# A change to a kernel

A Trainium2 kernel in raw Bass. Each change is traced through the code before it is run; then its result is given, and at the end why.

## The inputs

From the reference program:

~~~python
kernel_name = 'mk_hybrid_d1_jaxref_r8_591ad9'
~~~

The reference program's inputs, by name, type and shape:

~~~text
L0_attn_a_hidden_states: float32 [8, 512, 128]
L0_attn_a_ln_weight: float32 [128]
L0_attn_a_ln_bias: float32 [128]
L0_attn_a_k_weight: float32 [512, 128]
L0_attn_a_q_weight: float32 [512, 128]
L0_attn_a_bias: float32 [128]
L0_attn_b_w_qkv: float32 [384, 128]
L0_attn_b_w_out: float32 [128, 128]
L0_ffn_gate_w: float32 [128, 8]
L0_ffn_gate_b: float32 [8]
L0_ffn_w1: float32 [8, 128, 512]
L0_ffn_b1: float32 [8, 512]
L0_ffn_w2: float32 [8, 512, 128]
L0_ffn_b2: float32 [8, 128]
L0_ffn_ws1: float32 [128, 512]
L0_ffn_bs1: float32 [512]
L0_ffn_ws2: float32 [512, 128]
L0_ffn_bs2: float32 [128]
~~~

## The kernel

This version passes the check below. Parts that the changes do not touch are left out, as marked.

~~~python
from contextlib import ExitStack
import numpy as np
import concourse.bass as bass
from concourse import mybir
ALU = mybir.AluOpType
ACT = mybir.ActivationFunctionType
F32 = mybir.dt.float32
F16 = mybir.dt.float16
BF16 = mybir.dt.bfloat16
U32 = mybir.dt.uint32
I32 = mybir.dt.int32
AX = mybir.AxisListType
RMAX = bass.bass_isa.ReduceOp.max
P = 128
LN_EPS = 1e-5
HEADS, HEAD_DIM = 16, 8
E = 8
TPG = 4
# ... lines 19 to 25 stand in the diff
def wait(engine, semaphore, value):
    if isinstance(value, int) and value <= 0:
        return
    engine.wait_ge(semaphore, value)
def settle(engine, passed):
    engine.sem_inc(passed, 1)
def steps(engine, count, unroll, parts, table=None):
    most = max(lag for lag, _ in parts)
    first = unroll * (1 + -(-max(0, most - 1) // unroll)) if unroll > 2 else 2 * -(-(most + 1) // 2)
    loops = max(0, (count - first) // unroll)
    def straight(s):
        for lag, part in parts:
            u = s - lag
            if 0 <= u < count:
                part(u, u // unroll, u % unroll, *(table(u, 1) if table else ()))
    if loops < 2:
        for s in range(count + most):
            straight(s)
        return
    for s in range(first):
        straight(s)
    with engine.Fori(0, loops) as i:
        if table:
            known = table(i * unroll + (first - most), unroll + most)
        for k in range(unroll):
            for lag, part in parts:
                c = (k - lag) % unroll
                h = i + (first + k - lag - c) // unroll
                part(h * unroll + c, h, c, *([known[k - lag + most]] if table else ()))
    for s in range(first + loops * unroll, count + most):
        straight(s)
def build(nc, x_in, ln_w, ln_b, k_w, q_w, a_bias, w_qkv, w_out, gate_w, gate_b,
          w1, b1, w2, b2, ws1, bs1, ws2, bs2, out):
    B, S, D = x_in.shape
    NG = B * S // GT
    NT = NG * TPG
    TOK = NT * P
    assert D == P and S == GT
    REGION = TOK + RU
    UNITS = (2 * TOK + E * (RU - 1)) // RU
    UNITS = -(-UNITS // 4) * 4
    SPARE = UNITS - 2 * TOK // RU
    PADS = E + SPARE
    NA = 2 * NG
    WE = (E + 1) * HB * P
    routed = nc.dram_tensor("routed_rows", [E * REGION + SPARE * RU, ROW], F16).ap()
    results = nc.dram_tensor("expert_results", [2 * TOK + PADS * RU, D], F32).ap()
    ctx = ExitStack()
    with ctx:
        def sb(name, shape, dt=F32):
            return ctx.enter_context(nc.sbuf_tensor(name, shape, dt))
        def sem(name):
            return ctx.enter_context(nc.semaphore(name))
        X = sb("X", [P, NT, D])
        big = sb("big", [P, NA * 1024])
        w1_stage = big[:, 0:WE]
        w2_stage = big[:, WE:2 * WE]
# ... lines 83 to 92 left out
        W1H, W1L = sb("W1H", [P, WE], F16), sb("W1L", [P, WE], F16)
        W2H, W2L = sb("W2H", [P, WE], F16), sb("W2L", [P, WE], F16)
        KW, KT, QW = sb("KW", [P, HB, D]), sb("KT", [P, HB * P]), sb("QW", [P, HB, D])
        WQKV, WQKVT = sb("WQKV", [P, 3, D]), sb("WQKVT", [P, 3 * D])
        WO, WOT = sb("WO", [P, D]), sb("WOT", [P, D])
        GWT, GB = sb("GWT", [P, E]), sb("GB", [P, E])
        GS = sb("GS", [P, 2, E], F16)
# ... lines 100 to 105 left out
        onesb, before = sb("onesb", [P, P], BF16), sb("before", [P, P], BF16)
# ... lines 107 to 109 left out
        unit_no = sb("unit_no", [P, UNITS])
        iota_i = sb("iota_i", [P, UNITS], I32)
        dest = sb("dest", [P, NT, 2], I32)
        halfneg, quarter, tiny = sb("halfneg", [P, 1]), sb("quarter", [P, 1]), sb("tiny", [P, 1])
        amax, amaxr = sb("amax", [P, 4]), sb("amaxr", [P, 4])
# ... lines 115 to 120 stand in the diff
        RS, VA, VB, EST = (sb(n, [P, NT]) for n in ("RS", "VA", "VB", "EST"))
        PB = sb("PB", [P, 2, HB, GT])
        quarters = PB[:].rearrange("p r b t -> p (r b t)")
        XN = quarters[:, 0:2 * GT].rearrange("p (r t d) -> p r t d", r=2, t=TPG)
# ... lines 125 to 133 left out
        XHL = carve([2 * TPG * ROW]).bitcast(F16).rearrange("p (r t c n) -> p r t c n", r=2, t=TPG, c=2)
        HF = SC
        pad_rows = carve([PADS * RS_TILES * ROW // 2]).bitcast(F16).rearrange("p (e r n) -> p e r n",
# ... lines 137 to 141 left out
        CBS, CT = carve([2, TPG, E + 1]), carve([2, TPG, P])[0:E + 1]
        SLQ = sb("SLQ", [P, 2, TPG, 2], U32)
        GW = sb("GW", [P, NT, 2])
        CB = sb("CB", [P, NT, E + 1])
        DD, TH = sb("DD", [P, NT]), sb("TH", [P, NT])
        IXF, SLF = sb("IXF", [P, NT, 2]), sb("SLF", [P, NT, 2])
# ... lines 148 to 154 left out
        UW, UB = sb("UW", [P, UNITS], I32), sb("UB", [P, UNITS], I32)
        routing_at = carved[0]
        LG, MX = carve([NT, E]), carve([NT, 8])
        IX = carve([NT, 8]).bitcast(U32)
        OH, CB2, EX, PLACE = carve([2, NT, E]), carve([2, NT, E]), carve([E, NT]), carve([NT, E])
        SLT = CB2
        assert carved[0] <= NA * 1024, carved[0]
        carved[0] = routing_at
        XG = carve([4 * ROW]).bitcast(F16).rearrange("p (u r n) -> p u r n", u=4, r=RS_TILES)
# ... lines 164 to 169 stand in the diff
        QF, KF = carve([2, GT]), carve([2, TPG, D])
        QP, KP = carve([2, GT]), carve([2, TPG, D])
        QM, KM = YSQ, RN
        VF = carve([2, TPG, D + 1])
# ... lines 174 to 176 left out
        OT = carve([2, GT])
        assert carved[0] <= NA * 1024, carved[0]
        PA = [ctx.enter_context(nc.psum_tensor(f"PA{i}", [P, 1024], F32)) for i in range(2)]
        PBk = [ctx.enter_context(nc.psum_tensor(f"PB{i}", [P, 512], F32)) for i in range(2)]
        PC = [ctx.enter_context(nc.psum_tensor(f"PC{i}", [P, 512], F32)) for i in range(2)]
        a_read = [sem(f"a_read{i}") for i in range(2)]
        b_read = [sem(f"b_read{i}") for i in range(2)]
        c_read = [sem(f"c_read{i}") for i in range(2)]
# ... lines 185 to 190 left out
        for layer in range(2):
            if layer:
                USES.append(("linear", (3 * per, 3 * per), (2 * per, 2 * per), (2 * per, 2 * per)))
            USES += [(f"gate{layer}", (0, 0), (per, per), (per, per)),
                     (f"route{layer}", (0, 0), (0, 0), (1, 1)),
                     (f"shared{layer}", (NA // 2, NA // 2), (per, per), (per, per)),
                     (f"routed{layer}", (half_units,) * 2, (half_units,) * 2, (half_units,) * 2)]
# ... lines 198 to 201 left out
                    return n
                n += rings["ABC".index(ring)][slot]
            raise ValueError(part)
# ... lines 205 to 211 stand in the diff
            s_ready u_ready r_ready c_ready w_ready v_ready z_ready
            at_ready sq_ready p3_ready s6_ready p9_ready o_ready ss_ready rx_ready
            xh_ready xl_ready xt_ready gate_ready route_step pm_ready counts_ready places_ready
            gap_ready th_ready routed_out_ready rows_ready
            cbs_ready cbt_ready scattered0 scattered1 h1_ready hh_ready hl_ready y_ready
            table_step table_ready pads_made pads_stored
            xg_loaded0 xg_loaded1 xg_loaded2 xg_loaded3 tr_ready rh_ready rhh_ready
            rhl_ready ro_ready dst_ready result_stored0 result_stored1 result_stored2
            result_stored3 yg_loaded0 yg_loaded1 x_moe1 x_moe
            l_xt l_q_ready l_kv_ready l_qe l_ke l_qf l_kf l_vf
            l_state l_kvm l_out l_nrm l_rnr l_ot l_fin ones_made stored""".split()
        s = {n: sem(n) for n in names}
        ROUTE_STEPS = 2 * NT + 13
# ... lines 225 to 229 left out
        scattered = [s[f"scattered{i}"] for i in range(2)]
# ... lines 231 to 234 left out
        def table_values(engine_type, table, stride):
            def values(u, n):
                _, found = nc.values_load_multi_w_load_instructions(
                    table[0:1, bass.ds(u, n)], [engine_type], min_val=0, max_val=(E - 1) * stride,
# ... lines 239 to 244 stand in the diff
            sp.dma_start(X[:, 0:NT // 2, :], x_view[:, 0:NT // 2, :]).then_inc(s["x_loaded"], 16)
            sp.dma_start(X[:, NT // 2:NT, :], x_view[:, NT // 2:NT, :]).then_inc(s["x_loaded"], 16)
            sp.dma_start(KW[:], k_w.rearrange("(b p) d -> p b d", p=P)).then_inc(s["kw_loaded"], 16)
            small = [(LNW[:], ln_w.unsqueeze(1)), (LNB[:], ln_b.unsqueeze(1)),
# ... lines 249 to 254 left out
            for dst, src in small:
                sp.dma_start(dst, src).then_inc(s["small_loaded"], 16)
# ... lines 257 to 259 left out
            sp.dma_start(w1_stage[:, E * HB * P:WE], ws1).then_inc(s["w1_loaded"], 16)
            sp.dma_start(w2_stage[:, 0:E * HB * P].rearrange("p (e h d) -> p e h d", e=E, h=HB),
                         w2.rearrange("e (h p) d -> p e h d", p=P)).then_inc(s["w2_loaded"], 16)
            sp.dma_start(w2_stage[:, E * HB * P:WE].rearrange("p (h d) -> p h d", h=HB),
                         ws2.rearrange("(h p) d -> p h d", p=P)).then_inc(s["w2_loaded"], 16)
            for layer in range(2):
                sp.wait_ge(s["table_ready"], layer + 1)
                sp.wait_ge(s["pads_made"], 2)
                for e in range(E):
                    row = sp.value_load(PADI[0:1, e:e + 1], min_val=0, max_val=E * REGION - RU)
                    sp.dma_start(routed[bass.ds(row, RU), :].rearrange("(r p) n -> p r n", p=P),
                                 pad_rows[:, e, :, :]).then_inc(s["pads_stored"], 16)
                if layer == 0:
                    for t in range(SPARE):
                        r0 = E * REGION + t * RU
                        sp.dma_start(routed[r0:r0 + RU, :].rearrange("(r p) n -> p r n", p=P),
                                     pad_rows[:, E + t, :, :]).then_inc(s["pads_stored"], 16)
                sp.wait_ge(s["pads_stored"], 16 * (E * (layer + 1) + SPARE))
                for k in range(2):
# ... lines 279 to 285 stand in the diff
                                 routed[bass.ds(row, RU), :].rearrange("(r p) n -> p r n", p=P)).then_inc(xg_loaded[k], 16)
                steps(sp, UNITS, 4, [(0, load_rows)])
                for k in range(4):
                    sp.wait_ge(result_stored[k], 16 * RS_TILES * (UNITS // 4) * (layer + 1))
                def load_results(g, h, k):
                    wait(sp, s["x_moe"], layer * NG + g - 1)
                    sp.dma_start(YG[:, k, :].rearrange("p (t c) -> p t c", t=TPG),
                                 results_view[:, bass.ds(g * TPG, TPG), :]).then_inc(yg_loaded[k], 16)
                steps(sp, NG, 2, [(0, load_results)])
            def store(g, h, k):
                sp.wait_ge(s["x_moe"], NG + 1 + g)
                sp.dma_start(out_view[:, bass.ds(g * TPG, TPG), :],
                             X[:, bass.ds(g * TPG, TPG), :]).then_inc(s["stored"], 16)
            steps(sp, NG, 2, [(0, store)])
            sp.wait_ge(s["stored"], 16 * NG)
        @block.gpsimd
        def _(pool):
            made = [0]
            def const(ins):
                made[0] += 1
                ins.then_inc(s["consts_made"], 1)
# ... lines 307 to 332 left out
            const(pool.iota(iota_i[:], pattern=[[1, UNITS]], base=0, channel_multiplier=0))
            const(pool.tensor_copy(unit_no[:], iota_i[:]))
            const(pool.iota(dest[:], pattern=[[2 * P, NT], [1, 2]], base=0, channel_multiplier=2))
# ... lines 336 to 338 left out
                return pool.tensor_tensor(out=dst, in0=src, in1=halfneg[:].to_broadcast([P, n]), op=ALU.pow)
            pool.wait_ge(s["k_squares"], HB)
# ... lines 341 to 347 stand in the diff
                pool.tensor_tensor(out=X[:, bass.ds(g * TPG, TPG), :], in0=X[:, bass.ds(g * TPG, TPG), :],
                                   in1=ABIAS[:].unsqueeze(1).to_broadcast([P, TPG, D]),
                                   op=ALU.add).then_inc(s["bias_added"], 1)
            pool.wait_ge(s["small_loaded"], 16 * 12)
            steps(pool, NG, 2, [(0, add_bias)])
            def square(n, h, k):
# ... lines 354 to 360 stand in the diff
                pool.tensor_tensor(out=SC[:, k, :], in0=RR[:, k, :], in1=RR[:, k, :],
                                   op=ALU.mult).then_inc(s["s6_ready"], 1)
            def x_scale(n, h, k):
# ... lines 364 to 367 left out
                wait(pool, c_read[slot], used("C", "value", slot) + h)
# ... lines 369 to 372 left out
                power(RX[:, slot, :], RX[:, slot, :], TPG).then_inc(s["rx_ready"], 1)
            steps(pool, NA, 4, [(1, sixth), (4, x_scale)])
# ... lines 375 to 381 stand in the diff
                if layer:
                    pool.wait_ge(s["x_moe"], 1)
                    pool.memset(VF[:, :, :, D:D + 1], 1.0).then_inc(s["ones_made"], 1)
                def scatter(n, h, k):
# ... lines 386 to 392 stand in the diff
                            pool.indirect_dma_start(
                                routed, bass.IndirectOffsetOnAxis(ap=SLQ[:, slot, t, c:c + 1], axis=0),
                                XHL[:, slot, t, c, :], None).then_inc(scattered[slot], 16)
                steps(pool, NA, 4, [(0, scatter)])
# ... lines 397 to 403 stand in the diff
                            results, bass.IndirectOffsetOnAxis(ap=DST[:, k, r:r + 1], axis=0),
                            YT[:, k, r, :], None).then_inc(result_stored[k], 16)
                steps(pool, UNITS, 4, [(0, store_results)])
        @block.scalar
        def _(act):
# ... lines 409 to 423 left out
            def query_norm(g, h, k):
                act.wait_ge(s["norm_a"], g + 1)
                wait(act, s["qt_a"], g - 1)
                act.activation(RN[:, k, :], PC[k][:], ACT.Abs_reciprocal_sqrt,
                               bias=tiny[:]).then_inc(c_read[k], 1)
            act.wait_ge(s["consts_made"], CONSTS)
            root(1)
            root(2)
# ... lines 432 to 440 stand in the diff
                wait(act, s["z_ready"], n - 3)
                settle(act, s["act_passed"])
                act.activation(RR[:, k, :], u, ACT.Abs_reciprocal_sqrt, scale=-1.0,
                               bias=1.0).then_inc(s["r_ready"], 1)
            def half_angle(n, h, k):
                act.wait_ge(s["c_ready"], n + 1)
                act.activation(RR[:, k, :], RR[:, k, :], ACT.Square, scale=-1.0,
# ... lines 448 to 474 left out
            for layer in range(2):
                if layer:
# ... lines 477 to 490 left out
                    def lin_turn_out(g, h, k):
                        act.wait_ge(s["l_ot"], g + 1)
                        wait(act, s["l_fin"], g - 1)
                        act.activation(OT[:, k, :], PA[k][:, 0:GT], ACT.Copy).then_inc(a_read[k], 1)
                    def lin_turn_x(g, h, k):
                        act.wait_ge(s["l_xt"], g + 1)
                        wait(act, s["l_kv_ready"], g - 1)
                        act.activation(XTF[:, k, :], PBk[k][:], ACT.Copy).then_inc(b_read[k], 1)
                    steps(act, NG, 2, [(1, lin_exp), (0, lin_turn_x), (2, lin_turn_out)])
                def hi_part(g, h, k):
# ... lines 501 to 503 left out
                    act.activation(XR[:, bass.ds(g * TPG, TPG), 0:D], XNG[:, k, :, :], ACT.Copy,
                                   scale=X_SCALE).then_inc(s["xh_ready"], 1)
                def turn(g, h, k):
                    n = layer * NG + g
                    act.wait_ge(s["xt_ready"], n + 1)
                    act.activation(XT[:, bass.ds(g, 1), :, :].rearrange("p a c t -> p (a c t)"),
                                   PBk[k][:].bitcast(F16), ACT.Copy).then_inc(b_read[k], 1)
# ... lines 511 to 517 stand in the diff
                steps(act, NG, 2, [(0, hi_part), (1, turn)])
                act.wait_ge(s["gap_ready"], layer + 1)
                act.activation(TH[:], DD[:], ACT.Tanh, scale=0.5).then_inc(s["th_ready"], 1)
                def gates_slot(n, h, k):
# ... lines 522 to 525 left out
                    act.activation(CBS[:, slot, :, :], CB[:, bass.ds(g * TPG, TPG), :],
                                   ACT.Copy).then_inc(s["cbs_ready"], 1)
                def turn_gates(n, h, k):
# ... lines 529 to 533 left out
                    act.activation(CT[:, slot, :, :].rearrange("p t c -> p (t c)"),
                                   PBk[slot][0:E + 1, :], ACT.Copy).then_inc(b_read[slot], 1)
                def shared_gelu(n, h, k):
# ... lines 537 to 539 left out
                    for b in range(2):
                        col = E * HB + 2 * (k % 2) + b
                        ins = act.activation(HF[:, k, b * GT:(b + 1) * GT], PA[k % 2][:, b * GT:(b + 1) * GT],
                                             ACT.Gelu, scale=INV1, bias=B1T[:, col:col + 1])
                    ins.then_inc(a_read[k % 2], 1)
                wait(act, s["hl_ready"], layer * NA)
                wait(act, s["rhl_ready"], layer * UNITS)
                act.wait_ge(s["routed_out_ready"], layer + 1)
                steps(act, NA, 4, [(0, shared_gelu), (1, turn_gates), (0, gates_slot)])
                def routed_gelu(u, h, k, b1_at):
                    m = layer * UNITS + u
                    act.wait_ge(s["rh_ready"], m + 1)
                    wait(act, s["rhl_ready"], m - 3)
                    settle(act, s["act_passed"])
                    for b in range(HB):
                        ins = act.activation(HF[:, k, b * RU:(b + 1) * RU], PA[k % 2][:, b * RU:(b + 1) * RU],
                                             ACT.Gelu, scale=INV1, bias=B1T[:, bass.ds(b1_at + b, 1)])
                    ins.then_inc(a_read[k % 2], 1)
                def routed_out(u, h, k, _):
# ... lines 559 to 567 stand in the diff
                      table_values(mybir.EngineType.Activation, UB, HB))
        @block.tensor
        def _(pe):
            pe.wait_ge(s["consts_made"], CONSTS)
            pe.wait_ge(s["k_normed"], HB)
            for b in range(HB):
                last = pe.transpose(PBk[0][:, b * P:(b + 1) * P], KW[:, b, :], ident[:])
            last.then_inc(s["setup_t"], 1)
# ... lines 576 to 580 left out
            pe.transpose(PC[0][:, 0:nb], B1R[:], ident[0:nb, 0:nb]).then_inc(s["setup_t"], 1)
            def query_turn(g, h, k):
                pe.wait_ge(s["xn_done"], TPG * (g + 1))
                wait(pe, b_read[k], used("B", "query", k) + h)
                for t in range(TPG):
                    last = pe.transpose(PBk[k][:, t * P:(t + 1) * P], XN[:, k, t, :], ident[:])
                last.then_inc(s["yt_a"], 1)
# ... lines 588 to 592 left out
            def score(n, h, k):
# ... lines 594 to 596 left out
                for b in range(2):
                    blk = 2 * (k % 2) + b
                    last = pe.matmul(PA[k % 2][:, b * GT:(b + 1) * GT], KT[:, blk * P:(blk + 1) * P],
# ... lines 600 to 603 left out
            def value(n, h, k):
# ... lines 605 to 609 left out
                for t in range(TPG):
                    for b in range(HB):
                        last = pe.matmul(PC[slot][:, t * D:(t + 1) * D], PB[:, slot, b, t * P:(t + 1) * P],
# ... lines 613 to 615 left out
            for layer in range(2):
                if layer:
                    part = "linear"
                    def lin_qkv(g, h, k):
# ... lines 620 to 623 left out
                        for t in range(TPG):
                            last = pe.matmul(PA[k][:, t * 2 * D:(t + 1) * 2 * D],
                                             XTF[:, k, t * P:(t + 1) * P], WQKVT[:, D:3 * D])
                        last.then_inc(s["l_kv_ready"], 1)
                    def lin_state(g, h, k):
# ... lines 629 to 631 left out
                        for t in range(TPG):
                            last = pe.matmul(PBk[k][:, 0:D + 1], KF[:, k, t, :], VF[:, k, t, :],
                                             start=(t == 0), stop=(t == TPG - 1))
                        last.then_inc(s["l_state"], 1)
                    def lin_out(g, h, k):
# ... lines 637 to 639 left out
                        for t in range(TPG):
                            last = pe.matmul(PA[k][:, t * 256:t * 256 + D + HEADS],
                                             QF[:, k, t * P:(t + 1) * P], KVM[:, k, :])
                        last.then_inc(s["l_out"], 1)
                    def lin_turn_out(g, h, k):
                        pe.wait_ge(a_read[k], read("A", part, k, 3 * h + 1))
                        for t in range(TPG):
                            last = pe.transpose(PA[k][:, t * P:(t + 1) * P], OB2[:, k, t, :], ident[:])
                        last.then_inc(s["l_ot"], 1)
                    def lin_turn_x(g, h, k):
                        pe.wait_ge(s["xn_done"], 2 * NT + TPG * (g + 1))
                        wait(pe, b_read[k], used("B", part, k) + 2 * h)
                        for t in range(TPG):
                            last = pe.transpose(PBk[k][:, t * P:(t + 1) * P], XN[:, k, t, :], ident[:])
                        last.then_inc(s["l_xt"], 1)
                    def lin_project(g, h, k):
                        pe.wait_ge(a_read[k], read("A", part, k, 3 * h + 2))
                        wait(pe, c_read[k], used("C", part, k) + 2 * h + 1)
                        for t in range(TPG):
                            last = pe.matmul(PC[k][:, t * D:(t + 1) * D], OT[:, k, t * P:(t + 1) * P], WOT[:])
# ... lines 660 to 664 left out
                def turn(g, h, k):
# ... lines 666 to 669 left out
                    for c in range(2):
                        for t in range(TPG):
                            o = c * GT + t * P
                            last = pe.transpose(t16[:, o:o + P],
# ... lines 674 to 676 left out
                def gate(g, h, k):
                    pe.wait_ge(b_read[k], read("B", gp, k, h))
                    wait(pe, c_read[k], used("C", gp, k) + h)
                    for t in range(TPG):
                        for i, (c, w) in enumerate(((0, 0), (0, 1), (1, 0), (1, 1))):
                            x = XT[:, bass.ds(g, 1), c, t * P:(t + 1) * P].rearrange("p a t -> p (a t)")
                            last = pe.matmul(PC[k][:, t * E:(t + 1) * E], x, GS[:, w, :],
# ... lines 684 to 695 left out
                def shared_up(n, h, k):
                    g, m = 2 * h + k // 2, layer * NA + n
                    wait(pe, a_read[k % 2], used("A", sp_, k % 2) + 2 * h + k // 2)
                    for b in range(2):
# ... lines 700 to 704 left out
                        last = pe.matmul(o, W1L[:, c:c + P], xh, start=False, stop=True)
                    last.then_inc(s["h1_ready"], 1)
                def gate_turn(n, h, k):
# ... lines 708 to 712 left out
                    for t in range(TPG):
                        last = pe.transpose(PBk[slot][0:E + 1, t * P:(t + 1) * P], CBS[:, slot, t, :], ident[:])
                    last.then_inc(s["cbt_ready"], 1)
                def shared_down(n, h, k):
# ... lines 717 to 720 left out
                    wait(pe, c_read[slot], used("C", sp_, slot) + h)
                    pe.wait_ge(b_read[slot], read("B", sp_, slot, h))
                    for t in range(TPG):
                        o = PC[slot][:, t * D:(t + 1) * D]
                        for b in range(HB):
                            c = (E * HB + b) * P
                            hh, hl = HH[:, slot, b, t * P:(t + 1) * P], HL[:, slot, b, t * P:(t + 1) * P]
                            pe.matmul(o, hh, W2H[:, c:c + P], start=(b == 0), stop=False)
                            pe.matmul(o, hh, W2L[:, c:c + P], start=False, stop=False)
# ... lines 730 to 736 stand in the diff
                def routed_turn(u, h, k, _):
                    pe.wait_ge(xg_loaded[k], 16 * (layer * (UNITS // 4) + h + 1))
                    wait(pe, b_read[k % 2], used("B", rp, k % 2) + 2 * h + k // 2)
                    t16 = PBk[k % 2][:, 0:RU].bitcast(F16)
                    for c in range(2):
                        for r in range(RS_TILES):
                            o = c * RU + r * P
                            last = pe.transpose(t16[:, o:o + P], XG[:, k, r, c * P:(c + 1) * P], identh[:])
                    last.then_inc(s["tr_ready"], 1)
                def routed_up(u, h, k, w_at):
# ... lines 747 to 749 left out
                    for b in range(HB):
# ... lines 751 to 754 left out
                        last = pe.matmul(o, W1L[:, at], xh, start=False, stop=True)
                    last.then_inc(s["rh_ready"], 1)
                def routed_down(u, h, k, w_at):
# ... lines 758 to 760 left out
                    for r in range(RS_TILES):
                        o = PC[k % 2][:, r * D:(r + 1) * D]
                        for b in range(HB):
# ... lines 764 to 768 left out
                            last = pe.matmul(o, hh, W2L[:, at], start=False, stop=(b == HB - 1))
# ... lines 770 to 774 left out
        def _(dve):
            xg = lambda g: bass.ds(g * TPG, TPG)
# ... lines 777 to 820 left out
            def normalise_a(g, h, k):
# ... lines 822 to 824 left out
            def query(g, h, k):
                dve.wait_ge(c_read[k], read("C", "query", k, h))
# ... lines 827 to 839 left out
            dve.tensor_copy(B1T[:], PC[0][:, 0:(E + 1) * HB]).then_inc(c_read[0], 1)
            dve.wait_ge(s["x_loaded"], 32)
# ... lines 842 to 854 stand in the diff
            dve.tensor_reduce(amax[:, 3:4], B1T[:], AX.X, ALU.max,
                              apply_absolute_value=True).then_inc(s["amax_made"], 1)
            dve.wait_ge(s["amax_reduced"], 1)
            made = [0]
            def scale(ins):
                made[0] += 1
                ins.then_inc(s["scales_made"], 1)
                dve.wait_ge(s["scales_made"], made[0])
# ... lines 863 to 867 left out
            scale(dve.tensor_scalar(scl[:, 0:3], scl[:, 0:3], 2.0 ** 14, None, ALU.mult))
            scale(dve.tensor_scalar(SH, SH, 2.0 ** 15, None, ALU.mult))
            scale(dve.tensor_scalar(INV1, scl[:, 8:9], 2.0 ** -14 / X_SCALE, None, ALU.mult))
            scale(dve.tensor_scalar(INVG, scl[:, 10:11], 2.0 ** -14 / X_SCALE, None, ALU.mult))
            scale(dve.scalar_tensor_tensor(INV2, scl[:, 9:10], 2.0 ** -29, bound, ALU.mult, ALU.mult))
            scale(dve.tensor_tensor(SB, S2, SH, ALU.mult))
            assert made[0] == SCALE_STEPS
            dve.tensor_scalar(B2A[:], B2A[:], SB[0:E + 1], None, ALU.mult).then_inc(s["bias_scaled"], 1)
            dve.tensor_scalar(GS[:, 0, :], GWT[:], SG, None, ALU.mult).then_inc(s["gate_split"], 1)
# ... lines 877 to 889 stand in the diff
                dve.tensor_scalar(SC[:, k, :], PA[k % 2][:], 1.0 - 1e-6, -1.0 + 1e-6, ALU.min,
                                  ALU.max).then_inc(a_read[k % 2], 1)
            def cosine(n, h, k):
                dve.wait_ge(s["r_ready"], n + 1)
                dve.scalar_tensor_tensor(RR[:, k, :], big[:, bass.ds(n * 1024, 1024)], 1.0, RR[:, k, :], ALU.subtract,
                                         ALU.mult).then_inc(s["c_ready"], 1)
            def tangent(n, h, k):
                dve.wait_ge(s["v_ready"], n + 1)
                dve.tensor_tensor(big[:, bass.ds(n * 1024, 1024)], SC[:, k, :], RR[:, k, :],
# ... lines 899 to 910 left out
            def add_values(n, h, k):
# ... lines 912 to 916 left out
                for t in range(TPG):
                    row = X[:, bass.ds(g * TPG + t, 1), :].rearrange("p a d -> p (a d)")
                    last = dve.scalar_tensor_tensor(row, PC[slot][:, t * D:(t + 1) * D],
# ... lines 920 to 926 left out
            for layer in range(2):
# ... lines 928 to 993 left out
                def routing():
# ... lines 995 to 1026 left out
                    dve.tensor_tensor(PLACE, PC[1][:, 0:NT * E].rearrange("p (t e) -> p t e", t=NT),
                                      EX.rearrange("p e t -> p t e"), ALU.add).then_inc(c_read[1], 1)
                    for k in range(2):
                        dve.wait_ge(c_read[k], read("C", rt, k, 0))
                    step(*[dve.tensor_tensor(SLT[:, c, :, :], PLACE, OH[:, c, :, :], ALU.mult)
                           for c in range(2)])
                    for c in range(2):
                        ins = dve.tensor_reduce(SLF[:, :, c], SLT[:, c, :, :], AX.X, ALU.add)
                        if c == 0:
                            step(ins)
                    ins.then_inc(s["routed_out_ready"], 1)
# ... lines 1038 to 1040 left out
                def rows(n, h, k):
                    if k % 2:
                        return
                    g, slot = 2 * h + k // 2, k // 2
                    wait(dve, scattered[slot], 16 * 2 * TPG * (layer * per + h))
# ... lines 1046 to 1053 stand in the diff
                    dve.wait_ge(a_read[k % 2], read("A", sp_, k % 2, 2 * h + k // 2))
                    g = 2 * h + k // 2
                    wait(dve, s["y_ready"], layer * NG + g - 1)
                    b = slice(2 * (k % 2), 2 * (k % 2) + 2)
# ... lines 1058 to 1060 left out
                    dve.scalar_tensor_tensor(HL[:, slot, b, :], hf, SH, HH[:, slot, b, :], ALU.mult,
                                             ALU.subtract).then_inc(s["hl_ready"], 1)
                def shared_add(n, h, k):
# ... lines 1064 to 1067 left out
                    dve.scalar_tensor_tensor(X[:, xg(g), :], PC[slot][:].rearrange("p (t d) -> p t d", t=TPG),
                                             INV2, X[:, xg(g), :], ALU.mult, ALU.add).then_inc(c_read[slot], 1)
# ... lines 1070 to 1104 left out
                wait(dve, s["rhl_ready"], layer * UNITS)
                table()
                steps(dve, NA, 4, [(3, shared_add), (0, later_rows), (0, shared_split)])
                def routed_copy(u, h, k):
                    m = layer * UNITS + u
                    dve.wait_ge(s["tr_ready"], m + 1)
                    wait(dve, s["rh_ready"], m - 1)
                    dve.tensor_copy(XT2[:, k % 2, :, :].rearrange("p c t -> p (c t)"),
                                    PBk[k % 2][:, 0:RU].bitcast(F16)).then_inc(b_read[k % 2], 1)
                def routed_dest(u, h, k):
# ... lines 1115 to 1121 stand in the diff
                    wait(dve, s["ro_ready"], m - 1)
                    dve.tensor_scalar(HHF[:, k % 2, 0:HB * RU], HF[:, k, 0:HB * RU], SH, None,
                                      ALU.mult).then_inc(s["rhh_ready"], 1)
                    dve.wait_ge(s["rhh_ready"], m + 1)
                    dve.scalar_tensor_tensor(HLF[:, k % 2, 0:HB * RU], HF[:, k, 0:HB * RU], SH, HHF[:, k % 2, 0:HB * RU],
                                             ALU.mult, ALU.subtract).then_inc(s["rhl_ready"], 1)
                steps(dve, UNITS, 4, [(0, routed_copy), (2, routed_split), (2, routed_dest)])
                def combine(g, h, k):
# ... lines 1130 to 1145 stand in the diff
                    def bn_combined(g, h, k):
                        dve.wait_ge(s["x_moe"], g + 1)
                        settle(dve, s["dve_passed"])
                        bn(2, g)
                    steps(dve, NG, 2, [(0, combine), (1, bn_combined)])
# ... lines 1151 to 1170 left out
~~~

## The check

Each version is built for the chip and then run in the instruction-level simulator with its race detector on. The run must end, and the outputs must be finite and agree with the reference within bounds. A version can fail by a data race, a semaphore race, a deadlock, NaN or inf, wrong values, a read of memory that it has not written, or a refusal by the build. The simulator fills memory that was never written with NaN and refuses most reads of bytes that still belong to an earlier tile.

## Change 1, to the kernel above

~~~diff
--- before.py
+++ after.py
@@ -19,7 +19,8 @@
 GT = TPG * P
 HB = 4
 X_SCALE = 1024.0
-ROW = 2 * P + 2
+ROW = 2 * P + 4
+AT_DEST, AT_GATE = 2 * P, 2 * P + 2
 QUARTER_PI = float(np.pi / 4)
 RS_TILES = 2
 RU = RS_TILES * P
@@ -115,6 +116,7 @@
         scl = sb("scl", [P, 12])
         S1, S2, SG, SH = (scl[:, i:i + 1] for i in range(4))
         INV1, INV2, INVG, SB = (scl[:, i:i + 1] for i in range(4, 8))
+        peaks = sb("peaks", [P, 2, NG])
         kss, krs = sb("kss", [P, HB]), sb("krs", [P, HB])
         BN = sb("BN", [P, NT, 6])
         MEAN, VAR = sb("MEAN", [P, NT]), sb("VAR", [P, NT])
@@ -164,6 +166,7 @@
         XT2 = carve([2 * RU]).bitcast(F16).rearrange("p (u c t) -> p u c t", u=2, c=2)
         YT = carve([4, RS_TILES, D])
         DST = sb("DST", [P, 4, RS_TILES], U32)
+        GI = sb("GI", [P, 4, RS_TILES])
         YG = RR[:, 0:2, :]
         assert carved[0] <= NA * 1024, carved[0]
         carved[0] = parts_at
@@ -205,7 +208,7 @@
         def read(ring, part, slot, n):
             return used(ring, part, slot) + n + 1
         names = """x_loaded kw_loaded small_loaded w1_loaded w2_loaded consts_made
-            scales_made amax_made amax_reduced gate_split bias_scaled w_hi w_split
+            scales_made peak_made amax_made amax_reduced gate_split bias_scaled w_hi w_split
             k_squares k_prepared k_rs k_normed setup_t wot_copied pool_passed act_passed dve_passed
             bn_done stat_step var_ready root_ready xn_done
             yt_a ysq_a norm_a qt_a bias_added
@@ -239,6 +242,12 @@
                     skip_runtime_bounds_check_because="the table's experts are clamped")
                 return found
             return values
+        def lo_parts(engine, pieces):
+            for n, lo, hi, stage, scale, c in pieces:
+                part_ = slice(c * WE // 2, (c + 1) * WE // 2)
+                engine.wait_ge(s["w_hi"], n)
+                engine.scalar_tensor_tensor(lo[:, part_], stage[:, part_], scale, hi[:, part_], ALU.mult,
+                                            ALU.subtract).then_inc(s["w_split"], 1)
         block = ctx.enter_context(nc.Block())
         @block.sync
         def _(sp):
@@ -279,7 +288,7 @@
                     sp.wait_ge(scattered[k], 16 * NT * (layer + 1))
                 def load_rows(u, h, k):
                     wait(sp, s["tr_ready"], layer * UNITS + u - 3)
-                    wait(sp, s["dst_ready"], layer * UNITS + u - 3)
+                    wait(sp, s["dst_ready"], 2 * (layer * UNITS + u - 3))
                     row = sp.value_load(URI[0:1, bass.ds(u, 1)], min_val=0,
                                         max_val=E * REGION + (SPARE - 1) * RU)
                     sp.dma_start(XG[:, k, :, :],
@@ -341,7 +350,7 @@
             pool.tensor_scalar(kss[:], kss[:], 1e-24, None, ALU.max).then_inc(s["k_prepared"], 1)
             pool.wait_ge(s["k_prepared"], 1)
             power(krs[:], kss[:], HB).then_inc(s["k_rs"], 1)
-            pool.wait_ge(s["amax_made"], 4)
+            pool.wait_ge(s["amax_made"], 3)
             pool.partition_all_reduce(amaxr[:], amax[:], P, RMAX).then_inc(s["amax_reduced"], 1)
             def add_bias(g, h, k):
                 pool.wait_ge(s["xn_done"], TPG * (g + 1))
@@ -354,7 +363,8 @@
                 pool.wait_ge(a_read[k % 2], read("A", "score", k % 2, 2 * h + k // 2))
                 pool.tensor_tensor(out=big[:, bass.ds(n * 1024, 1024)], in0=SC[:, k, :], in1=SC[:, k, :],
                                    op=ALU.mult).then_inc(s["u_ready"], 1)
-            pool.wait_ge(s["w_split"], 2)
+            lo_parts(pool, ((3, W2L, W2H, w2_stage, S2, 0),))
+            pool.wait_ge(s["w_split"], 4)
             steps(pool, NA, 4, [(0, square)])
             def sixth(n, h, k):
                 pool.wait_ge(s["p3_ready"], n + 1)
@@ -375,7 +385,7 @@
             pool.wait_ge(s["at_ready"], NA)
             pool.memset(pad_rows[:], 0.0).then_inc(s["pads_made"], 1)
             pool.wait_ge(s["pads_made"], 1)
-            pool.iota(pad_rows[:, :, :, 2 * P:ROW].bitcast(I32),
+            pool.iota(pad_rows[:, :, :, AT_DEST:AT_GATE].bitcast(I32),
                       pattern=[[RU, PADS], [P, RS_TILES], [0, 1]], base=2 * TOK,
                       channel_multiplier=1).then_inc(s["pads_made"], 1)
             for layer in range(2):
@@ -386,7 +396,7 @@
                     if k % 2:
                         return
                     slot = k // 2
-                    pool.wait_ge(s["rows_ready"], 3 * (layer * NG + 2 * h + k // 2 + 1))
+                    pool.wait_ge(s["rows_ready"], 4 * (layer * NG + 2 * h + k // 2 + 1))
                     settle(pool, s["pool_passed"])
                     for t in range(TPG):
                         for c in range(2):
@@ -397,7 +407,7 @@
                 def store_results(u, h, k):
                     n = layer * UNITS + u
                     pool.wait_ge(c_read[k % 2], read("C", f"routed{layer}", k % 2, 2 * h + k // 2))
-                    pool.wait_ge(s["dst_ready"], n + 1)
+                    pool.wait_ge(s["dst_ready"], 2 * (n + 1))
                     settle(pool, s["pool_passed"])
                     for r in range(RS_TILES):
                         pool.indirect_dma_start(
@@ -432,9 +442,11 @@
             steps(act, NG, 2, [(1, query_norm), (0, query_affine)])
             act.wait_ge(s["scales_made"], SCALE_STEPS)
             act.wait_ge(s["w1_loaded"], 32)
-            act.activation(W1H[:], w1_stage, ACT.Copy, scale=S1).then_inc(s["w_hi"], 1)
             act.wait_ge(s["w2_loaded"], 32)
-            act.activation(W2H[:], w2_stage, ACT.Copy, scale=S2).then_inc(s["w_hi"], 1)
+            for hi, stage, scale_ in ((W1H, w1_stage, S1), (W2H, w2_stage, S2)):
+                for c in range(2):
+                    part_ = slice(c * WE // 2, (c + 1) * WE // 2)
+                    act.activation(hi[:, part_], stage[:, part_], ACT.Copy, scale=scale_).then_inc(s["w_hi"], 1)
             def inverse_cosine(n, h, k):
                 act.wait_ge(s["u_ready"], n + 1)
                 u = big[:, bass.ds(n * 1024, 1024)]
@@ -511,7 +523,7 @@
                 root(roots(1 + 2 * layer))
                 wait(act, s["h1_ready"], layer * NA)
                 wait(act, s["xl_ready"], layer * NG)
-                wait(act, s["rows_ready"], layer * 3 * NG)
+                wait(act, s["rows_ready"], layer * 4 * NG)
                 if layer == 0:
                     act.wait_ge(s["s_ready"], NA)
                     act.wait_ge(s["o_ready"], NG)
@@ -559,9 +571,12 @@
                     m = layer * UNITS + u
                     act.wait_ge(s["ro_ready"], m + 1)
                     wait(act, result_stored[k], 16 * RS_TILES * (layer * (UNITS // 4) + h))
+                    act.wait_ge(s["dst_ready"], 2 * (m + 1))
                     settle(act, s["act_passed"])
-                    act.activation(YT[:, k, :, :].rearrange("p r d -> p (r d)"), PC[k % 2][:, 0:RS_TILES * D],
-                                   ACT.Copy, scale=INV2).then_inc(c_read[k % 2], 1)
+                    for r in range(RS_TILES):
+                        last = act.activation(YT[:, k, r, :], PC[k % 2][:, r * D:(r + 1) * D],
+                                              ACT.Copy, scale=GI[:, k, r:r + 1])
+                    last.then_inc(c_read[k % 2], 1)
                 act.wait_ge(s["table_ready"], layer + 1)
                 act.wait_ge(s["hl_ready"], (layer + 1) * NA)
                 steps(act, UNITS, 4, [(3, routed_out), (0, routed_gelu)],
@@ -730,7 +745,7 @@
                             pe.matmul(o, hl, W2H[:, c:c + P], start=False, stop=False)
                         last = pe.matmul(o, CT[:, slot, t, :], B2A[:], start=False, stop=True)
                     last.then_inc(s["y_ready"], 1)
-                pe.wait_ge(s["w_split"], 2)
+                pe.wait_ge(s["w_split"], 4)
                 pe.wait_ge(s["bias_scaled"], 1)
                 steps(pe, NA, 4, [(0, shared_up), (1, gate_turn), (2, shared_down)])
                 rp = f"routed{layer}"
@@ -842,13 +857,16 @@
             dve.wait_ge(s["consts_made"], CONSTS)
             steps(dve, NG, 2, [(0, lambda g, h, k: bn(0, g))])
             statistics(0)
-            steps(dve, NG, 2, [(2, query), (0, normalise_a)])
+            def largest_weights(g, h, k):
+                n = WE // NG
+                for i, stage in ((0, w1_stage), (1, w2_stage)):
+                    dve.tensor_reduce(peaks[:, i, bass.ds(g, 1)], stage[:, bass.ds(g * n, n)], AX.X, ALU.max,
+                                      apply_absolute_value=True).then_inc(s["peak_made"], 1)
             dve.wait_ge(s["w1_loaded"], 32)
             dve.wait_ge(s["w2_loaded"], 32)
-            dve.tensor_reduce(amax[:, 0:1], w1_stage, AX.X, ALU.max,
-                              apply_absolute_value=True).then_inc(s["amax_made"], 1)
-            dve.tensor_reduce(amax[:, 1:2], w2_stage, AX.X, ALU.max,
-                              apply_absolute_value=True).then_inc(s["amax_made"], 1)
+            steps(dve, NG, 2, [(0, normalise_a), (2, query), (0, largest_weights)])
+            dve.wait_ge(s["peak_made"], 2 * NG)
+            dve.tensor_reduce(amax[:, 0:2], peaks[:], AX.X, ALU.max).then_inc(s["amax_made"], 1)
             dve.tensor_reduce(amax[:, 2:3], GWT[:], AX.X, ALU.max,
                               apply_absolute_value=True).then_inc(s["amax_made"], 1)
             dve.wait_ge(c_read[0], 1)
@@ -877,13 +895,8 @@
             dve.wait_ge(s["gate_split"], 1)
             dve.scalar_tensor_tensor(GS[:, 1, :], GWT[:], SG, GS[:, 0, :], ALU.mult,
                                      ALU.subtract).then_inc(s["gate_split"], 1)
-            dve.wait_ge(s["w_hi"], 1)
-            dve.scalar_tensor_tensor(W1L[:], w1_stage, S1, W1H[:], ALU.mult,
-                                     ALU.subtract).then_inc(s["w_split"], 1)
-            dve.wait_ge(s["w_hi"], 2)
-            dve.scalar_tensor_tensor(W2L[:], w2_stage, S2, W2H[:], ALU.mult,
-                                     ALU.subtract).then_inc(s["w_split"], 1)
-            dve.wait_ge(s["w_split"], 2)
+            lo_parts(dve, ((1, W1L, W1H, w1_stage, S1, 0), (2, W1L, W1H, w1_stage, S1, 1),
+                           (4, W2L, W2H, w2_stage, S2, 1)))
             def clip(n, h, k):
                 dve.wait_ge(s["s_ready"], n + 1)
                 wait(dve, s["z_ready"], n - 3)
@@ -1046,8 +1059,10 @@
                     settle(dve, s["dve_passed"])
                     dve.tensor_copy(XHL[:, slot, :, :, 0:2 * P], XR[:, xg(g), :].unsqueeze(2).to_broadcast(
                         [P, TPG, 2, 2 * P])).then_inc(s["rows_ready"], 1)
-                    dve.tensor_copy(XHL[:, slot, :, :, 2 * P:ROW].bitcast(I32),
+                    dve.tensor_copy(XHL[:, slot, :, :, AT_DEST:AT_GATE].bitcast(I32),
                                     dest[:, xg(g), :].unsqueeze(3)).then_inc(s["rows_ready"], 1)
+                    dve.tensor_copy(XHL[:, slot, :, :, AT_GATE:ROW].bitcast(F32),
+                                    GW[:, xg(g), :].unsqueeze(3)).then_inc(s["rows_ready"], 1)
                     dve.tensor_copy(SLQ[:, slot, :, :], SLF[:, xg(g), :]).then_inc(s["rows_ready"], 1)
                 def shared_split(n, h, k):
                     m, slot = layer * NA + n, k // 2
@@ -1115,7 +1130,9 @@
                     m = layer * UNITS + u
                     dve.wait_ge(xg_loaded[k], 16 * (layer * (UNITS // 4) + h + 1))
                     wait(dve, result_stored[k], 16 * RS_TILES * (layer * (UNITS // 4) + h))
-                    dve.tensor_copy(DST[:, k, :], XG[:, k, :, 2 * P:ROW].bitcast(U32).rearrange("p r n -> p (r n)")).then_inc(s["dst_ready"], 1)
+                    dve.tensor_copy(DST[:, k, :], XG[:, k, :, AT_DEST:AT_GATE].bitcast(U32).rearrange("p r n -> p (r n)")).then_inc(s["dst_ready"], 1)
+                    dve.tensor_scalar(GI[:, k, :], XG[:, k, :, AT_GATE:ROW].bitcast(F32).rearrange("p r n -> p (r n)"),
+                                      INV2, None, ALU.mult).then_inc(s["dst_ready"], 1)
                 def routed_split(u, h, k):
                     m = layer * UNITS + u
                     dve.wait_ge(a_read[k % 2], read("A", rp, k % 2, 2 * h + k // 2))
@@ -1130,16 +1147,11 @@
                     n = layer * NG + g
                     dve.wait_ge(yg_loaded[k], 16 * (layer * NG // 2 + h + 1))
                     dve.wait_ge(c_read[k], read("C", sp_, k, h))
-                    for t in range(TPG):
-                        row = X[:, bass.ds(g * TPG + t, 1), :].rearrange("p a d -> p (a d)")
-                        for c in range(2):
-                            gate = GW[:, bass.ds(g * TPG + t, 1), c]
-                            y = YG[:, k, (2 * t + c) * D:(2 * t + c + 1) * D]
-                            ins = dve.scalar_tensor_tensor(row, y, gate, row, ALU.mult, ALU.add)
-                            if c == 0:
-                                ins.then_inc(s["x_moe1"], 1)
-                                dve.wait_ge(s["x_moe1"], TPG * n + t + 1)
-                    ins.then_inc(s["x_moe"], 1)
+                    x = X[:, xg(g), :]
+                    y = YG[:, k, :].rearrange("p (t c d) -> p t c d", t=TPG, c=2)
+                    dve.tensor_tensor(x, y[:, :, 0, :], x, ALU.add).then_inc(s["x_moe1"], 1)
+                    dve.wait_ge(s["x_moe1"], n + 1)
+                    dve.tensor_tensor(x, y[:, :, 1, :], x, ALU.add).then_inc(s["x_moe"], 1)
                 if layer:
                     steps(dve, NG, 2, [(0, combine)])
                 else:
~~~

### Trace

1. Hunks in order.
- ROW goes 258 to 260 fp16; AT_DEST=256, AT_GATE=258.
- New `peaks` [P,2,NG], new `GI` [P,4,2], new semaphore `peak_made`.
- `lo_parts` is shared by Vector and Pool; it waits on `w_hi` and increments `w_split`.
- SP `load_rows`: the `dst_ready` wait is doubled.
- Pool: `amax_made` 4 to 3; Pool makes one quarter of the low weights, then waits `w_split` 4; the iota range is written AT_DEST:AT_GATE; `rows_ready` 3 to 4 per group; the `dst_ready` wait is doubled.
- Act: W1H/W2H in halves; `routed_out` scales per row by GI.
- PE: `w_split` 2 to 4.
- Vector: weight maxima move into the query loop, whose parts are reordered; lo parts; a gate copy in `rows`; GI in `routed_dest`; `combine` becomes two whole-group adds.

2. Layout of ROW=260. XHL is 2*4*2*260 = 4160 fp16 = 2080 words, and `carve([2 * TPG * ROW])` gives 2080. `pad_rows` takes PADS*2*260/2 words, matching its e, r, n view. XG is 4*2*260 fp16 = 1040 words, and `carve([4 * ROW])` gives 1040. Row pitch is 520 bytes, the destination field starts at 512 and the gate field at 516, all multiples of 4, so the I32, U32 and F32 views meet the element-alignment rule that the Trainium skill gives for SBUF operands. The carve total cannot be formed from the printed lines; growth is 16 words, 2*PADS words and 8 words, while `peaks` and `GI` add under a few hundred bytes.

3. Are the gate bytes of a pad row written before its DMA? `pool.memset(pad_rows[:], 0.0)` covers all 260 columns, then the iota fills only 256:258. SP waits `pads_made` 2. The gate is therefore 0.0, and a pad unit's result becomes 0 times a finite value. Closed by the memset.

4. Peaks. `n = WE // NG` with WE = 9*4*128 = 4608; slices g*n for g=0..NG-1 tile the stage where NG divides 4608, as a power of two up to 512 does. Each trip increments `peak_made` twice; the wait is 2*NG. `tensor_reduce(amax[:, 0:2], peaks[:], AX.X, ...)` reduces the innermost NG and leaves [P,2]. The values are already absolute. `amax_made` now gets 1 (weights), 1 (GWT), 1 (B1T) = 3, which is what Pool waits for. The stage waits on both loads stand ahead of the loop.

5. Can placing `normalise_a(g)` ahead of `query(g-2)` deadlock? The wait of `normalise_a` is left out. XN has two slots, so the natural need is the PE turn of g-2. That turn needs `xn_done` of g-2 and the PBk slot of g-4. Act's `query_norm(g)` waits `qt_a` >= g-1, which means query g-2. For g=4: turn 2 needs slot use 0, released at the latest by query 0, which Vector ran in step 2. No printed wait makes turn 2 need query 2. Waiting earlier for the weights depends only on SP loads, whose printed lines wait for nothing from Vector. No cycle is visible.

6. Weight halves. Act's order is W1 half 0 (`w_hi` 1), W1 half 1 (2), W2 half 0 (3), W2 half 1 (4). Vector takes 1, 2, 4 with W1 c=0, W1 c=1, W2 c=1; Pool takes 3 with W2 c=0. All four quarters are made once. `w_split` has two incrementing engines, but each waiter asks for 4, the whole total, so no subset can meet it. S2 is read on Pool after `w_hi` 3, which follows Act's `scales_made` wait.

7. Is the Pool instruction legal? Its operands are fp32 stage, a [P,1] scalar, fp16 W2H and fp16 W2L, all SBUF, so the PSUM ban does not apply. Whether Pool offers `scalar_tensor_tensor` the Trainium skill does not say; this stays a residual risk of refusal.

8. Vector's `wait_ge(w_split, 2)` before `clip` is gone. Could a later Vector write hit the stage while Pool reads it? `clip` writes SC; SC is live with all NA*1024 columns of big, since `tangent` reads SC and writes big[n*1024], so SC is apart from big. `tangent` waits `v_ready`, downstream of `square`, which Pool issues only after `w_split` 4. `square` itself, the first writer of big, is behind the same wait. PE reads W1L and W2L after 4.

9. `rows`. Four increments: data, dest, gate, SLQ. First group: Pool waits 4; last of layer 1: 4*2*NG. Act's wait is layer*4*NG. Shapes: `XHL[:, slot, :, :, AT_GATE:ROW].bitcast(F32)` is [P,4,2,1], and `GW[:, xg(g), :].unsqueeze(3)` is [P,4,2,1]. Reuse of XHL stays behind the `scattered` wait. Is GW ready? Its writer lies in left-out lines; the printed code shows CB being consumed after `routed_out_ready` for the same gates, and SLF, which `rows` also reads, is the last thing `routing` makes. No printed line places GW later.

10. A gate's low half, read as fp16, can have an all-ones exponent. Dest integers never did so. Between XHL, `routed` and XG the DMA has equal dtypes and so only moves bits; PE transposes only columns 0:256; the arithmetic readers bitcast first. Whether the simulator's non-finite check looks at a DMA's fp16 view is not shown, so this remains a possible E rather than a finding.

11. `routed_dest`. Two increments per unit: DST, then GI. `load_rows(4)` waits 2*(4-3)=2, so both reads of unit 0 are done before its XG slot is overwritten; for u=39, 2*36=72 covers unit 35. Pool waits 2(n+1), Act 2(m+1). Is GI overwritten while Act reads it? Unit u waits `result_stored[k]` for unit u-4, which follows Pool's `c_read` wait, which follows Act's second activation; the Trainium skill calls the ScalarE queue strict FIFO, so the first one is covered too.

12. Deadlock through the new Act wait? `routed_out(u)` runs at Act step u+3 and wants Vector step u+2. It already wanted `ro_ready(u)`, hence `routed_split(u)` in that same Vector step. `routed_dest(u)` additionally needs results of u-4, stored after Act step u-1, and Act's gelu of u has already passed that. u=4: needs `routed_out(0)` at Act step 3, fine. Acyclic.

13. Values. GI = gate*INV2, so YT = gate*INV2*PC, the product `combine` used to form. The r index of GI agrees with PC columns r*D and YT[:, k, r]. The second-layer bias enters through CT and B2A, untouched. In `combine`, y [P,4,2,128] matches columns (2t+c)*D; `x_moe1` rises once per group and the wait is n+1 with n=layer*NG+g, so the second add sees the first. `x_moe` still rises once.

14. Weighing. No printed line yields a certain fault. The riskiest new access is Act's read of GI, closed by `act.wait_ge(s["dst_ready"], 2 * (m + 1))` and, on reuse, by the `result_stored` wait. Residual risks are the fp16 bit patterns of gates in flight, the Pool instruction, and the unseen carve margin. The forecast is a pass.

Verdict before the run: it passes the check (chance of passing: 70 in 100).

### Result

The version was refused by the build.

~~~text
ValueError: I-886: Engine Pool is invalid for TensorScalarPtr instruction. Must be DVE. A scalar_tensor_tensor runs only on the Vector engine (DVE), and the compiler refuses the program. Use nc.vector.scalar_tensor_tensor
  line 1180, in kernel: build(nc, *args, out)
  line 310, in build: @block.gpsimd
  line 366, in _: lo_parts(pool, ((3, W2L, W2H, w2_stage, S2, 0),))
  line 249, in lo_parts: engine.scalar_tensor_tensor(lo[:, part_], stage[:, part_], scale, hi[:, part_], ALU.mult,
~~~

## Trying a fix

The build refuses instruction I-886 at Pool: a `scalar_tensor_tensor`, lowered to TensorScalarPtr, runs only on Vector. Line 366, `lo_parts(pool, ((3, W2L, W2H, w2_stage, S2, 0),))`, passes Pool as `engine` to line 249, which issues that instruction. Step 7 left this open; operand types and SBUF placement do not matter. Vector's three pieces through the same helper are legal.

A repair must make W2L's first half as `stage * S2 - W2H` and keep the fourth `w_split` increment. Moving the piece to Vector would do, but gives up Pool's share. Two `tensor_tensor` instructions keep it, with S2 broadcast as `power` broadcasts `halfneg`. The second reads the first's result, so a wait or an explicit drain must separate them; here a semaphore of its own does.

~~~diff
--- before.py
+++ after.py
@@ -209,5 +209,5 @@
             return used(ring, part, slot) + n + 1
         names = """x_loaded kw_loaded small_loaded w1_loaded w2_loaded consts_made
-            scales_made peak_made amax_made amax_reduced gate_split bias_scaled w_hi w_split
+            scales_made peak_made amax_made amax_reduced gate_split bias_scaled w_hi w_scaled w_split
             k_squares k_prepared k_rs k_normed setup_t wot_copied pool_passed act_passed dve_passed
             bn_done stat_step var_ready root_ready xn_done
@@ -364,5 +364,10 @@
                 pool.tensor_tensor(out=big[:, bass.ds(n * 1024, 1024)], in0=SC[:, k, :], in1=SC[:, k, :],
                                    op=ALU.mult).then_inc(s["u_ready"], 1)
-            lo_parts(pool, ((3, W2L, W2H, w2_stage, S2, 0),))
+            pool.wait_ge(s["w_hi"], 3)
+            pool.tensor_tensor(out=w2_stage[:, 0:WE // 2], in0=w2_stage[:, 0:WE // 2],
+                               in1=S2.to_broadcast([P, WE // 2]), op=ALU.mult).then_inc(s["w_scaled"], 1)
+            pool.wait_ge(s["w_scaled"], 1)
+            pool.tensor_tensor(out=W2L[:, 0:WE // 2], in0=w2_stage[:, 0:WE // 2],
+                               in1=W2H[:, 0:WE // 2], op=ALU.subtract).then_inc(s["w_split"], 1)
             pool.wait_ge(s["w_split"], 4)
             steps(pool, NA, 4, [(0, square)])
~~~

Pool now issues only `tensor_tensor`, which it already uses. The in-place product follows Act's read through `w_hi` 3 and Vector's maxima through `amax_made` 3; Vector's remaining piece reads the other half. `w_split` still totals 4. New risks are mixed fp32 and fp16 operands on Pool and one more semaphore. The refusal may also have hidden a fault in unseen lines, most likely where GW is written before `rows`. A pass remains likelier. Chance of passing: 73 in 100.

The patched version produced NaN or inf.

~~~text
NonfiniteError: big has 3 nan elements, 0.009014423076923078%
~~~

### A second try, on top of the first

The refusal is gone, and a fault it hid now shows. Three elements at 0.009014423% make a view of 33280 = 128 × 260: one scatter's `XHL[:, slot, t, c, :]`, which is carved from `big`. The change's copy into `AT_GATE:ROW` puts fp32 gates in fp16 rows; a low half with all-ones exponent reads as NaN, as step 10 feared. About one half-word in 32 does so, so three in 128 fits.

A repair must move rows in a type in which every word is finite. As fp32, gates are themselves, destinations are small bit patterns, and pairs of finite fp16 values cannot have an all-ones 8-bit exponent. `load_rows` would meet the same NaN, so `routed` and all its DMAs need that type.

~~~diff
--- before.py
+++ after.py
@@ -70,5 +70,5 @@
     NA = 2 * NG
     WE = (E + 1) * HB * P
-    routed = nc.dram_tensor("routed_rows", [E * REGION + SPARE * RU, ROW], F16).ap()
+    routed = nc.dram_tensor("routed_rows", [E * REGION + SPARE * RU, ROW // 2], F32).ap()
     results = nc.dram_tensor("expert_results", [2 * TOK + PADS * RU, D], F32).ap()
     ctx = ExitStack()
@@ -278,10 +278,10 @@
                     row = sp.value_load(PADI[0:1, e:e + 1], min_val=0, max_val=E * REGION - RU)
                     sp.dma_start(routed[bass.ds(row, RU), :].rearrange("(r p) n -> p r n", p=P),
-                                 pad_rows[:, e, :, :]).then_inc(s["pads_stored"], 16)
+                                 pad_rows[:, e, :, :].bitcast(F32)).then_inc(s["pads_stored"], 16)
                 if layer == 0:
                     for t in range(SPARE):
                         r0 = E * REGION + t * RU
                         sp.dma_start(routed[r0:r0 + RU, :].rearrange("(r p) n -> p r n", p=P),
-                                     pad_rows[:, E + t, :, :]).then_inc(s["pads_stored"], 16)
+                                     pad_rows[:, E + t, :, :].bitcast(F32)).then_inc(s["pads_stored"], 16)
                 sp.wait_ge(s["pads_stored"], 16 * (E * (layer + 1) + SPARE))
                 for k in range(2):
@@ -292,5 +292,5 @@
                     row = sp.value_load(URI[0:1, bass.ds(u, 1)], min_val=0,
                                         max_val=E * REGION + (SPARE - 1) * RU)
-                    sp.dma_start(XG[:, k, :, :],
+                    sp.dma_start(XG[:, k, :, :].bitcast(F32),
                                  routed[bass.ds(row, RU), :].rearrange("(r p) n -> p r n", p=P)).then_inc(xg_loaded[k], 16)
                 steps(sp, UNITS, 4, [(0, load_rows)])
@@ -408,5 +408,5 @@
                             pool.indirect_dma_start(
                                 routed, bass.IndirectOffsetOnAxis(ap=SLQ[:, slot, t, c:c + 1], axis=0),
-                                XHL[:, slot, t, c, :], None).then_inc(scattered[slot], 16)
+                                XHL[:, slot, t, c, :].bitcast(F32), None).then_inc(scattered[slot], 16)
                 steps(pool, NA, 4, [(0, scatter)])
                 def store_results(u, h, k):
~~~

Both sides of each row DMA become fp32 with 130 columns, so bytes, row pitch and index arithmetic stay the same and no cast arises. The 520-byte pitch keeps every row 4-byte aligned. PE still transposes the fp16 columns 0:256, and the destination and gate readers keep their bitcasts. The remaining risks are a left-out use of `routed`, and a later fault in `routed_out` or `combine` that this run did not reach; a pass is expected. Chance of passing: 86 in 100.

The patched version passed the check.

The passing run shows that the first patch cures the refusal and keeps Pool's quarter. The second moves the same bytes and quiets a false alarm. It gives up the fp16 finiteness test on rows at those DMAs. No run tested the `load_rows` or pad edits alone, and the patched version was not run on a chip.

## Why change 1 failed

The message itself gives the deciding rule: `scalar_tensor_tensor` belongs to Vector alone. Before the change Vector made all the low parts.

The second rule is inferred from the runs of the two tries, since the message names no instruction: the simulator judges a DMA's source for finiteness in the declared type, even where bits are only copied. Earlier rows ended in destination integers, which passed as fp16. A chip copies the gate's bits unchanged, since both sides have one dtype.

The trace in hindsight. Step 7 stood at the right place and left it open: "this stays a residual risk of refusal." It checked dtypes and memory, then let the engine question go, and step 14 listed it among residual risks at 70 for a pass. Step 14's "No printed line yields a certain fault" is false: the printed `lo_parts(pool, ((3, W2L, W2H, w2_stage, S2, 0),))` is the line that the build refuses. The printed code gave a hint, not proof: before the change every printed `scalar_tensor_tensor` is on `dve`, while Pool's printed elementwise work is `tensor_tensor`, `tensor_scalar` and `tensor_copy`. The change was the first to move this instruction to Pool, so the refusal deserved the top rank.

The count in step 6, "each waiter asks for 4, the whole total", is sound on the race question, but it presumes that the Pool quarter exists, and no program was built.

Step 10 found the second fault and called it "a possible E rather than a finding". The run after the first try made it a finding. The patched version passes with the rows declared as fp32, and step 10's remark that the DMA "only moves bits" holds.

To carry over. When a change hands an instruction to another engine, directly or through a helper that takes the engine as an argument, check that instruction against that engine first; `scalar_tensor_tensor` is refused on Pool. When it packs another type into a row, check the finiteness of the row in the type that its DMA declares.
